# A change to a kernel

A Trainium2 kernel in raw Bass. Each change is traced through the code before it is run; then its result is given, and at the end why.

## The inputs

From the reference program:

~~~python
kernel_name = 'mk_vit_tower_d1_tok_img512_r4_383f45'
~~~

The reference program's inputs, by name, type and shape:

~~~text
x: float32 [128, 3, 224, 224]
L0_tok_W: float32 [128, 2352]
L0_tok_b: float32 [128]
L0_tok_class_token: float32 [1, 128]
L0_tok_pos_embed: float32 [65, 128]
L0_attn_in_proj_w: float32 [128, 128]
L0_attn_conv_v_w: float32 [64, 1, 3]
L0_attn_conv_hs_w: float32 [64, 1, 3]
L0_attn_hs_proj_w: float32 [24, 64]
L0_attn_dt_proj_w: float32 [64, 8]
L0_attn_dt_proj_b: float32 [64]
L0_attn_A_log: float32 [64, 8]
L0_attn_D_param: float32 [64]
L0_attn_out_proj_w: float32 [128, 128]
L0_ffn_w_gating: float32 [128, 6]
L0_ffn_gamma: float32 [128]
L0_ffn_w1: float32 [6, 128, 512]
L0_ffn_w2: float32 [6, 512, 128]
~~~

## The kernel

This version passes the check below. Parts that the changes do not touch are left out, as marked.

~~~python
import concourse.bass as bass
from concourse import mybir
from concourse.alu_op_type import AluOpType as ALU
from contextlib import ExitStack
F32 = mybir.dt.float32
I32 = mybir.dt.int32
ACT = mybir.ActivationFunctionType
AX = mybir.AxisListType
ds = bass.ds
B, C, IMG = 128, 3, 224
NP, PATCH = 8, 28
K = C * PATCH * PATCH
D = 128
L = NP * NP + 1
G = 2
GB = B // G
HB = GB // 2
NS = 8
CH = D // 2
E = 6
# ... lines 21 to 23 left out
NC = (L - 1) // CL
# ... lines 25 to 28 left out
TT = 4
NT = 1 + NC * TT
NX = 40
LW = L * HB
XW = LW // 5
SD = 2
NSC = 32 // SD
SEQ = SD * NS
# ... lines 37 to 41 left out
RW = D + 2
NO_TOKEN = 1 << 20
T_TM, T_CM, T_IN = 5, 12, 17
NSP = 3
NU = 10
def tower(nc, x_main, x_rem, w_main, w_rem, tok_b, cls, pos, w_in, cw_v, cw_h, w_hs, w_dt, b_dt,
          a_log, d_par, w_out, w_gate, gamma, w1, w2, consts, out):
    ctx = ExitStack()
    with ctx:
        def sb(name, shape, dt=F32):
            return ctx.enter_context(nc.sbuf_tensor(name, shape, dt))
        def sem(name):
            return ctx.enter_context(nc.semaphore(name))
# ... lines 55 to 62 left out
        lhs_xd = sb("lhs_xd", [128, 128])
        lhs_dt = sb("lhs_dt", [128, 128])
        wo = sb("wo", [128, 4, D])
        wg = sb("wg", [128, E])
        atab = sb("atab", [128, 32 * NS])
        hT = sb("hT", [128, G * NC, TT, RW])
        hC = sb("hC", [128, G, RW])
        stage_a = sb("stage", [128, 2, CW])
        xn_a = sb("xn", [128, 2, TT, D])
        h2s_a = sb("h2s", [128, 2, TT, D])
        xnT_a = sb("xnT", [128, 2, CW])
# ... lines 74 to 76 left out
        stage, xn, h2s, xnT, bst, mv, ln = ([t[:, q] for q in range(2)] for t in (stage_a, xn_a, h2s_a, xnT_a, bst_a, mv_a, ln_a))
# ... lines 78 to 80 left out
        vh = sb("vh", [128, 2, L + 2, HB])
        vz = sb("vz", [128, LW])
        uz = sb("uz", [128, LW])
        deltaT = sb("deltaT", [128, LW])
        duT = sb("duT", [128, LW])
        xdT = sb("xdT", [128, LW])
        yT = sb("yT", [128, LW])
        tA = sb("tA", [128, 2, SEQ * L])
        tB = sb("tB", [128, 2, SEQ * L])
# ... lines 90 to 93 left out
        rt = sb("rt", [128, 6, NT * E])
# ... lines 95 to 100 left out
        ps = [ctx.enter_context(nc.psum_tensor(f"ps{i}", [128, 512], F32)) for i in range(8)]
# ... lines 102 to 104 left out
        psG = ps[7]
        xsd = nc.dram_tensor("expert_scratch", [G * NX * 128, RW], F32).ap()
        flat_ring = ring[:, :, :].rearrange("p a b -> p (a b)")
        w1_sb = flat_ring[:, 0:E * H]
        w2_sb = flat_ring[:, E * H:2 * E * H]
        o = 2 * E * H
        assert o + NU * (RW + D) <= SLOTS * SK * CW
        xs_sb = flat_ring[:, o:o + NU * RW].rearrange("p (a b) -> p a b", a=NU)
        ys_sb = flat_ring[:, o + NU * RW:o + NU * (RW + D)].rearrange("p (a b) -> p a b", a=NU)
        hid = [hid_a[:, 0, :], hid_a[:, 1, :]]
        hidT = [hidT_a[:, 0, :], hidT_a[:, 1, :]]
# ... lines 116 to 121 stand in the diff
        bcol, clscol, b2col, dcol, gcol, onecol, clsp = (col[:, i:i + 1] for i in (0, 1, 2, 3, 4, 5, 6))
        cwv, cwh = col[:, 8:11], col[:, 11:14]
        s_const = sem("s_const")
# ... lines 125 to 139 left out
        s_rstd = sem("s_rstd")
        s_xn = sem("s_xn")
        s_cm = sem("s_cm")
        s_xnT = sem("s_xnT")
        s_vh = sem("s_vh")
        s_vh_out = sem("s_vh_out")
        s_conv = sem("s_conv")
        s_silu = sem("s_silu")
        s_pm = sem("s_pm")
        s_pm_out = sem("s_pm_out")
# ... lines 150 to 155 stand in the diff
        s_op = sem("s_op")
        s_op_out = sem("s_op_out")
        s_h2 = sem("s_h2")
        s_h2_st = [sem(f"s_h2_st{i}") for i in range(2)]
        s_lg = sem("s_lg")
        s_lg_out = sem("s_lg_out")
        s_xnn = sem("s_xnn")
        s_mask = sem("s_mask")
        s_dl = sem("s_dl")
        s_ex = sem("s_ex")
# ... lines 166 to 168 left out
        s_xs = [sem(f"s_xs{i}") for i in range(NU // 2)]
# ... lines 170 to 177 left out
        s_add = [sem(f"s_add{i}") for i in range(NU // 2)]
        NCONST = 16 * 13
        block = ctx.enter_context(nc.Block())
        def over_chunks(eng, body, group_start):
            for g in range(G):
                group_start(g)
                body(NC * g, 0, g, 0)
                body(NC * g + 1, 1, g, 1)
# ... lines 186 to 191 stand in the diff
        def _(sp):
            n = 0
            def load(dst, src):
                sp.dma_start(dst, src).then_inc(s_const, 16)
            def constants():
# ... lines 197 to 201 left out
                for half in range(2):
# ... lines 203 to 207 left out
            def chunk(c, h, g, first):
                for s in range(SLOTS):
                    if not (g == 0 and first == 0):
                        sp.wait_ge(s_ring_used, (SLOTS + 1) * (c - 1) + s + 1)
                    sp.dma_start(ring[:, s, :], x_main[ds(c, 1), s, :, :].rearrange("o p f -> (o p) f")).then_inc(s_slot[s], 16)
# ... lines 213 to 216 left out
                sp.dma_start(ring_rem[:, h, :], x_rem[ds(c, 1), :, :].rearrange("o p f -> (o p) f")).then_inc(s_rem[h], 16)
            over_chunks(sp, chunk, lambda g: None)
            sp.wait_ge(s_ring_used, (SLOTS + 1) * G * NC)
            sp.dma_start(w1_sb.rearrange("p (e h) -> p e h", e=E), w1).then_inc(s_ew, 16)
            sp.dma_start(w2_sb.rearrange("p (e c d) -> p (e c) d", e=E, c=H // 128), w2).then_inc(s_ew, 16)
            for g in range(G):
                og = out[g * GB:(g + 1) * GB, 1:L, :].rearrange("b (j t r) d -> j r b t d", t=TT, r=2)
                for j in range(9):
                    m = 9 * g + j
                    sp.wait_ge(s_h2, m + 1)
                    if j == 0:
                        sp.dma_start(out[g * GB:(g + 1) * GB, 0, :], h2s[m % 2][0:GB, 0, :]).then_inc(s_h2_st[m % 2], 32)
                    else:
                        for r in range(2):
                            sp.dma_start(og[j - 1, r], h2s[m % 2][GB * r:GB * r + GB, :, :]).then_inc(s_h2_st[m % 2], 16)
                xs_v = xsd[g * NX * 128:(g + 1) * NX * 128, :].rearrange("(n t p) d -> n p t d", t=2, p=128)
                sp.wait_ge(s_scat, 16 * NT * (g + 1))
                for q in range(NU // 2):
                    if g > 0:
                        sp.wait_ge(s_add[q], 32 * (NX // NU) * g)
                    sp.dma_start(xs_sb[:, 2 * q:2 * q + 2, :], xs_v[q]).then_inc(s_xs[q], 16)
                with sp.Fori(1, NX // NU) as i:
                    for q in range(NU // 2):
                        sp.wait_ge(s_add[q], i * 32 + 32 * (NX // NU) * g)
                        sp.dma_start(xs_sb[:, 2 * q:2 * q + 2, :],
                                     xs_v[ds(i * (NU // 2) + q, 1)].rearrange("o p t d -> (o p) t d")).then_inc(s_xs[q], 16)
            for q in range(NU // 2):
                sp.wait_ge(s_add[q], 32 * (NX // NU) * G)
        @block.tensor
        def _(pe):
# ... lines 247 to 265 left out
            def to_channels(widths, q):
                for t, w in enumerate(widths):
                    m = pe.transpose(psB[:, t * 128:t * 128 + w], xn[q][0:w, t, :], ident[0:w, 0:w])
                m.then_inc(s_cm, 1)
            def in_proj(n, width):
                pe.wait_ge(s_xnT, n + 1)
                if not (type(n) is int and n == 0):
                    pe.wait_ge(s_vh_out, n)
# ... lines 274 to 280 left out
            def unit_1(n, c):
                pe.wait_ge(s_tok_out, c + 1)
                pe.wait_ge(s_xn, n)
                to_tokens(stage[0], [128] * TT)
            def unit_2(n):
                pe.wait_ge(s_xn, n + 1)
                pe.wait_ge(s_xnT, n)
                to_channels([128] * TT, 0)
            def scan_projection(g, i):
                k = 10 * g + i
                if k >= 2:
# ... lines 292 to 298 stand in the diff
                if g > 0 or first >= 2:
                    pe.wait_ge(s_tok_out, c - 1)
                for t in range(KT):
                    if t == T_TM:
                        if g == 0 and first == 0:
                            pe.wait_ge(s_const, NCONST)
                            pe.wait_ge(s_init, 3)
                            to_tokens(hC[:, 0, :], [128])
# ... lines 307 to 327 left out
            pe.wait_ge(s_silu, 1)
            chunk(NC + 2, 0, 1, 2, {**{1 + k: k for k in range(5)}, **{7 + k: 5 + k for k in range(5)}})
            chunk(NC + 3, 1, 1, 3)
            with pe.Fori(NC // 2 + 2, NC) as i:
# ... lines 332 to 336 left out
            def out_step(g, i):
                m = 9 * g + i
                if i < 9:
                    nl, off = (1, 0) if i == 0 else (CL, (1 + CL * (i - 1)) * HB)
                    if m >= 2:
# ... lines 342 to 371 stand in the diff
                    if k % 2 == 0:
                        pe.wait_ge(s_xs[k // 2], (s - k) // NU * 16 + 16 * (NX // NU * g + 1) if type(s) is int
                                   else experts["pass"] * 16 + 16 * (NX // NU * g + 1))
                    if not (type(a) is int and a < 2):
                        pe.wait_ge(s_xp_out, a - 1)
                    pe.transpose(ps[k % 2][:, 0:128], xs_sb[:, k, 0:D], ident).then_inc(s_xp, 1)
                if do[1]:
                    b, q = a - 1, (k + 1) % 2
                    e = pe.value_load(texp[0:1, g, ds(s - 1, 1)], min_val=0, max_val=(E - 1) * H)
                    experts[(k - 1) % NU] = e
                    pe.wait_ge(s_xp_out, b + 1)
                    if not (type(b) is int and b < 2):
                        pe.wait_ge(s_hid, b - 1)
                    pe.matmul(ps[2 + q][:, :], xeT[q], w1_sb[:, ds(e, H)], start=True, stop=True).then_inc(s_up, 1)
                if do[2]:
                    b, q = a - 2, k % 2
                    pe.wait_ge(s_hid, b + 1)
                    if not (type(b) is int and b < 2):
                        pe.wait_ge(s_ht_out, b - 1)
                    for c in range(4):
                        mm = pe.transpose(ps[4 + q][:, c * 128:c * 128 + 128], hid[q][:, c * 128:c * 128 + 128], ident)
                    mm.then_inc(s_ht, 1)
                if do[3]:
                    b, q = a - 3, (k + 1) % 2
                    e = experts.get((k - 3) % NU)
                    if e is None:
                        e = pe.value_load(texp[0:1, g, ds(s - 3, 1)], min_val=0, max_val=(E - 1) * H)
                    pe.wait_ge(s_ht_out, b + 1)
                    if not (type(b) is int and b < 2):
                        pe.wait_ge(s_dn_out, b - 1)
                    for c in range(4):
                        mm = pe.matmul(ps[6 + q][:, 0:D], hidT[q][:, c * 128:c * 128 + 128],
                                       w2_sb[:, ds(e + c * D, D)], start=(c == 0), stop=(c == 3))
                    mm.then_inc(s_dn, 1)
            for g in range(G):
# ... lines 407 to 424 stand in the diff
                with pe.Fori(1, NX // NU) as i:
                    ex = {"pass": i}
                    for k in range(NU):
                        expert_step(g, i * NU + k, k, (1, 1, 1, 1), ex)
                ex = {}
                for k in range(3):
                    expert_step(g, NX + k, k, (0, k < 1, k < 2, 1), ex)
        @block.scalar
        def _(act):
            def ld(dst, src):
                act.dma_start(dst, src).then_inc(s_const_a, 16)
# ... lines 436 to 452 left out
            nc.scalar.drain()
            nc.scalar.mul(atab[:, :], atab[:, :], -1.0)
            nc.scalar.mul(b2col, b2col, 2.0).then_inc(s_init_a, 1)
            def norm(n, widths, src, q=0):
                act.wait_ge(s_rstd, n + 1)
                for t, w in enumerate(widths):
                    i = nc.scalar.activation(xn[q][0:w, t, :], src[0:w, t * D:(t + 1) * D], ACT.Identity,
                                             bias=ln[q][0:w, 3, t:t + 1], scale=ln[q][0:w, 2, t:t + 1])
                i.then_inc(s_xn, 1)
            def copy_cm(n, w, q=0):
                act.wait_ge(s_cm, n + 1)
                nc.scalar.activation(xnT[q][:, 0:w], psB[:, 0:w], ACT.Copy).then_inc(s_xnT, 1)
            def unit(n, dst, w):
                act.wait_ge(s_vh, n + 1)
                nc.scalar.activation(dst, psV[:, :].rearrange("p (k f) -> p k f", k=2)[:, :, 0:w], ACT.Copy).then_inc(s_vh_out, 1)
# ... lines 468 to 470 left out
            nc.scalar.drain()
# ... lines 472 to 474 left out
            def unit_of(c, g, first):
                if first == 0:
                    pos0 = (2 + CL * (NC - 1)) * HB
                else:
                    if first == 1 and g == 1:
                        act.wait_ge(s_conv, 1)
# ... lines 481 to 483 left out
            def chunk(c, h, g, first):
                if not (g == 0 and first == 0):
                    norm(c, [128] * TT, psA)
                    copy_cm(c, CW)
                    unit_of(c, g, first)
                copy_hT(c)
            def copy_hT(c):
                act.wait_ge(s_tok_out, c + 1)
                nc.scalar.activation(hT[:, ds(c, 1), :, 0:D].rearrange("p o t f -> p (o t) f"),
                                     stage[0].rearrange("p (t f) -> p t f", t=TT), ACT.Copy).then_inc(s_hT, 1)
            zf = tA[:, :, :].rearrange("p a b -> p (a b)")
# ... lines 495 to 504 stand in the diff
                        nc.scalar.activation(yT[:, sl], psM[(10 * g + i) % 2][:, 0:XW], ACT.Copy).then_inc(s_pm_out, 1)
# ... lines 506 to 521 stand in the diff
                zv = xsd.bitcast(I32).rearrange("(p r) d -> p (r d)", p=128)
                FW = G * NX * RW
                for o1 in range(0, FW, 1024):
                    w = min(1024, FW - o1)
                    act.dma_start(zv[:, o1:o1 + w], fill[:, 0:w]).then_inc(s_zero, 16)
            nc.scalar.drain()
# ... lines 528 to 530 left out
            with act.Fori(1, NC // 2) as i:
                chunk(i * 2, 0, 0, 2)
                chunk(i * 2 + 1, 1, 0, 2)
            fill_scratch()
            chunk(NC, 0, 1, 0)
            chunk(NC + 1, 1, 1, 1)
# ... lines 537 to 545 stand in the diff
            copy_hT(c)
            chunk(NC + 3, 1, 1, 3)
            decay(0, 0)
            decay(1, 1)
            with act.Fori(NC // 2 + 2, NC) as i:
                for k in range(2):
                    c, ks = i * 2 + k, i * (2 * NSP) + (NSP * k + 2 - (NC // 2 + 2) * 2 * NSP)
                    norm(c, [128] * TT, psA)
                    copy_cm(c, CW)
                    decay(ks, (NSP * k) % 2)
                    unit_of(c, 1, 4)
                    decay(ks + 1, (NSP * k + 1) % 2)
                    copy_hT(c)
                    decay(ks + 2, (NSP * k) % 2)
            norm(16, [128] * TT, psA)
            copy_cm(16, CW)
            unit(16, vhf[:, :, (2 + CL * (NC - 1)) * HB:(2 + CL * NC) * HB], CL * HB)
            for ks in range(4 * NSP + 2, NSC):
# ... lines 564 to 569 stand in the diff
                    if u >= 2:
                        act.wait_ge(s_h2_st[u % 2], 32 * (u // 2))
# ... lines 572 to 583 stand in the diff
                    act.wait_ge(s_xp, a + 1)
                    nc.scalar.activation(xeT[k % 2], ps[k % 2][:, 0:128], ACT.Copy, scale=gcol).then_inc(s_xp_out, 1)
                if do[1]:
                    q = (k + 1) % 2
                    act.wait_ge(s_up, a)
                    nc.scalar.activation(hid[q], ps[2 + q][:, :], ACT.Gelu).then_inc(s_hid, 1)
                if ht and do[2]:
# ... lines 591 to 618 stand in the diff
        def _(dve):
            def dr():
                nc.vector.drain()
            nc.vector.memset(lhs_xd[:, :], 0.0)
            nc.vector.memset(lhs_dt[:, :], 0.0)
# ... lines 624 to 626 left out
            dr()
# ... lines 628 to 633 left out
            nc.vector.tensor_tensor(clsp, clscol, posT[:, 0:1], ALU.mult).then_inc(s_init, 1)
            dr()
            nc.vector.tensor_copy(hC[:, :, 0:128], col[:, 6:7].rearrange("p (o f) -> p o f", o=1).broadcast_to([128, G, 128])).then_inc(s_init, 1)
            def stats(n, widths, src, q=0):
                for t, w in enumerate(widths):
                    nc.vector.bn_stats(bst[q][0:w, t, :], src[0:w, t * D:(t + 1) * D])
                dr()
                for t, w in enumerate(widths):
                    i = nc.vector.bn_aggr(mv[q][0:w, t, :], bst[q][0:w, t, :])
                i.then_inc(s_stat, 1)
            def unit_stats(c):
                dve.wait_ge(s_tm, c + 1)
                stats(c, [128] * TT, psA)
            def chunk(c, h, g, first):
                if not (g == 0 and first == 0):
                    unit_stats(c)
                evacuate(c, h, g)
            def evacuate(c, h, g):
# ... lines 652 to 654 left out
                pv = posT[:, ds(c * CL + (1 - g * NC * CL), CL)].rearrange("p (l o) -> p l o", o=1).broadcast_to([128, CL, GB])
                nc.vector.scalar_tensor_tensor(
# ... lines 657 to 677 stand in the diff
            def scan_prep(g):
                dve.wait_ge(s_sp, g + 1)
                nc.vector.tensor_scalar(duT[:, :], ef, 1.0, -1.0, ALU.add, ALU.add)
                dr()
                nc.vector.tensor_tensor(duT[:, :], ef, duT[:, :], ALU.subtract)
                dr()
                nc.vector.tensor_tensor(duT[:, :], duT[:, :], deltaT[:, :], ALU.add)
                dr()
# ... lines 686 to 720 stand in the diff
            chunk(0, 0, 0, 0)
            chunk(1, 1, 0, 1)
            with dve.Fori(1, NC // 2) as i:
                chunk(i * 2, 0, 0, 2)
# ... lines 725 to 731 stand in the diff
            prep_xd(0)
            evacuate(NC + 2, 0, 1)
# ... lines 734 to 736 left out
            with dve.Fori(NC // 2 + 2, NC) as i:
                for k in range(2):
                    unit_stats(i * 2 + k)
                    for j in range(NSP * k, NSP * k + NSP):
                        o1 = j - (NC // 2 + 2) * 2 * NSP
                        scan(i * (2 * NSP) + o1, j % 2, i * (2 * NSP * SD) + o1 * SD)
                    evacuate(i * 2 + k, k, 1)
            dve.wait_ge(s_tm, 17)
            stats(16, [128] * TT, psA)
            for ks in range(4 * NSP, NSC):
                scan(ks, ks % 2, ks * SD)
# ... lines 748 to 753 stand in the diff
                    if m >= 2:
                        dve.wait_ge(s_tm, m + 16)
                    if i == 0:
                        nc.vector.tensor_tensor(stage[m % 2][:, 0:w], psT[m % 2][:, 0:w], hC[:, g, 0:w], ALU.add).then_inc(s_op_out, 1)
                    else:
# ... lines 759 to 780 stand in the diff
            def over_e(ap):
                return ap.rearrange("p (t o) -> p t o", o=1).broadcast_to([128, NT, E])
            def route(g):
                e8 = cst[:, C_E8:C_E8 + E]
                e8b = e8.rearrange("p (o e) -> p o e", o=1).broadcast_to([128, NT, E])
                dr()
                nc.vector.tensor_reduce(r1[:, 0, :], lg[:, :, :], AX.X, ALU.max)
                dr()
                nc.vector.tensor_tensor(v3(1), lg[:, :, :], over_e(r1[:, 0, :]), ALU.is_ge)
                nc.vector.tensor_tensor(v3(2), lg[:, :, :], over_e(r1[:, 0, :]), ALU.subtract).then_inc(s_dl, 1)
# ... lines 791 to 797 left out
                nc.vector.memset(rt[GB:128, 0, 0:E], 0.0).then_inc(s_mask, 1)
                dve.wait_ge(s_ex, g + 1)
# ... lines 800 to 855 left out
                dr()
                nc.vector.tensor_scalar(slot[:, g, :], r1[:, 7, :], float(g * NX * 128), None, ALU.add).then_inc(s_route, 1)
            def expert_step(g, s, k, do, ht):
                a = s + g * NX
                if ht and do[0]:
                    dve.wait_ge(s_ht, a - 1)
                    nc.vector.tensor_copy(hidT[k % 2], ps[4 + k % 2][:, :]).then_inc(s_ht_out, 1)
                if do[1]:
                    j = (k - 3) % NU
                    dve.wait_ge(s_dn, a - 2)
# ... lines 866 to 890 stand in the diff
                    scan_end(1)
        @block.gpsimd
        def _(pool):
            def norm(n, nt, second, q=0):
                pool.wait_ge(s_stat, n + 1)
                v = slice(0, nt)
                ln, mv = ln_a[:, q], mv_a[:, q]
                nc.gpsimd.tensor_tensor(ln[:, 0, v], mv[:, v, 1], epsT[:, v], ALU.add)
                nc.gpsimd.tensor_scalar(ln[:, 1, v], mv[:, v, 0], -1.0, None, ALU.mult)
                nc.gpsimd.drain()
                nc.gpsimd.tensor_tensor(ln[:, 2, v], ln[:, 0, v], mhalf[:, v], ALU.pow)
                nc.gpsimd.drain()
                i = nc.gpsimd.tensor_tensor(ln[:, 3, v], ln[:, 1, v], ln[:, 2, v], ALU.mult)
                if second:
                    nc.gpsimd.tensor_tensor(ln[:, 4, v], ln[:, 2, v], ln[:, 2, v], ALU.mult)
                    nc.gpsimd.drain()
                    nc.gpsimd.tensor_tensor(ln[:, 4, v], ln[:, 4, v], mv[:, v, 1], ALU.mult)
                    nc.gpsimd.drain()
                    nc.gpsimd.tensor_scalar(ln[:, 4, v], ln[:, 4, v], EPS, None, ALU.add)
                    nc.gpsimd.drain()
                    i = nc.gpsimd.tensor_tensor(ln[:, 5, v], ln[:, 4, v], mhalf[:, v], ALU.pow)
                i.then_inc(s_rstd, 1)
            dv = deltaT[:, :].rearrange("p (l d) -> p d l", d=32)
# ... lines 914 to 920 stand in the diff
                    r = nc.gpsimd.tensor_tensor(t4[:, i, :, 1:L], d1, a1, ALU.mult)
                r.then_inc(s_expo, 1)
            last_token = nc.gpsimd.to_reg(B * L - 1)
            pool.wait_ge(s_init, 1)
            norm(0, 1, False)
            norm(1, TT, False)
            with pool.Fori(2, NC) as n:
                norm(n, TT, False)
            for n in range(NC, NC + 4):
                norm(n, TT, False)
# ... lines 931 to 943 left out
            for g in range(G):
# ... lines 945 to 949 left out
                for t in range(NT):
                    src = hC[0:GB, g, :] if t == 0 else hT[:, NC * g + (t - 1) // TT, (t - 1) % TT, :]
                    idx = slot[0:GB, g, 0:1] if t == 0 else slot[:, g, t:t + 1]
                    nc.gpsimd.indirect_dma_start(out=xsd, out_offset=bass.IndirectOffsetOnAxis(ap=idx, axis=0),
                                                 in_=src, in_offset=None).then_inc(s_scat, 16)
                for q in range(2):
                    pool.wait_ge(s_h2_st[q], 32 * ((9 * (g + 1) - q + 1) // 2))
                def add(a, k):
                    pool.wait_ge(s_dn_out, a + 1)
                    nc.gpsimd.nop(nofuse=True)
                    nc.gpsimd.indirect_dma_start(out=out.rearrange("b l d -> (b l) d"),
# ... lines 961 to 982 stand in the diff
    import concourse.bacc as bacc
    from concourse.bass_utils import run_bass_kernel_spmd as run
# ... lines 985 to 987 left out
    x = a["x"].reshape(G, GB, C, NP, PATCH, NP, PATCH).transpose(2, 4, 6, 0, 3, 5, 1).reshape(K, B * (L - 1))
# ... lines 989 to 1021 left out
~~~

## The check

Each version is built for the chip and then run in the instruction-level simulator with its race detector on. The run must end, and the outputs must be finite and agree with the reference within bounds. A version can fail by a data race, a semaphore race, a deadlock, NaN or inf, wrong values, a read of memory that it has not written, or a refusal by the build. The simulator fills memory that was never written with NaN and refuses most reads of bytes that still belong to an earlier tile.

## Change 1, to the kernel above

~~~diff
--- before.py
+++ after.py
@@ -116,6 +116,12 @@
         xeT = [xeT_a[:, 0, :], xeT_a[:, 1, :]]
         fill = yT[:, 0:1024].bitcast(I32)
         NZ = -(-G * NX * RW // 1024)
+        vz_g = [vz[:, :], vh[:, 0, 1:L + 1, :].rearrange("p l b -> p (l b)")]
+        uz_g = [uz[:, :], vh[:, 1, 1:L + 1, :].rearrange("p l b -> p (l b)")]
+        tA_b = [tA[:, 0, :], tA[:, 1, :], vz[:, 0:SEQ * L]]
+        tB_b = [tB[:, 0, :], tB[:, 1, :], vz[:, SEQ * L:2 * SEQ * L]]
+        N_OUT = 14
+        NPRE = NSC - NSP * (NX // NU)
         ident = cst[:, C_ID:C_ID + 128]
         ones_sq = cst[:, C_ONE:C_ONE + 128]
         tri = cst[:, C_TRI:C_TRI + 128]
@@ -150,6 +156,7 @@
         s_sp = sem("s_sp")
         s_du = sem("s_du")
         s_expo = sem("s_expo")
+        s_expo_d = sem("s_expo_d")
         s_decay = sem("s_decay")
         s_scan = sem("s_scan")
         s_y = sem("s_y")
@@ -186,6 +193,9 @@
                 with eng.Fori(1, NC // 2) as i:
                     body(i * 2 + NC * g, 0, g, 2)
                     body(i * 2 + (NC * g + 1), 1, g, 2)
+        PROJ_AT = {9: (0, 1), 10: (2, 3), 11: (4,), 12: (5, 6, 7), 13: (8, 9)}
+        def scan_parts(k):
+            return [divmod(n, 4) for n in range(4 * NSP) if n * NU // (4 * NSP) == k]
         def widths_of(j):
             return [GB] if j == 0 else [128] * TT
         @block.sync
@@ -292,7 +302,7 @@
                     pe.wait_ge(s_pm_out, k - 1)
                 if i == 5:
                     pe.wait_ge(s_pm_out, k)
-                src, lhs = (uz, lhs_xd) if i < 5 else (yT, lhs_dt)
+                src, lhs = (uz_g[g], lhs_xd) if i < 5 else (yT, lhs_dt)
                 pe.matmul(psM[k % 2][:, 0:XW], lhs[:, :], src[:, (i % 5) * XW:(i % 5 + 1) * XW],
                           start=True, stop=True).then_inc(s_pm, 1)
             def chunk(c, h, g, first, between={}):
@@ -342,30 +352,30 @@
                         pe.wait_ge(s_op_out, m - 1)
                     dst = psT[m % 2][:, 0:nl * GB].rearrange("p (l b) -> p l b", b=GB)
                     for half in range(2):
-                        for k, src in enumerate((vz, uz)):
+                        for k, src in enumerate((vz_g[g], uz_g[g])):
                             mm = pe.matmul(dst[:, :, HB * half:HB * half + HB], wo[:, 2 * half + k, :],
                                            src[:, off:off + nl * HB], start=(k == 0), stop=(k == 1))
                     mm.then_inc(s_op, 1)
-                if i >= 3:
-                    u = m - 3
-                    pe.wait_ge(s_xnT, u + 18)
-                    if u >= 1:
-                        pe.wait_ge(s_lg_out, u)
-                    for t, wd in enumerate(widths_of(i - 3)):
-                        mm = pe.matmul(psG[0:wd, t * 8:t * 8 + E], xnT[u % 2][:, t * 128:t * 128 + wd], wg[:, :],
-                                       start=True, stop=True)
-                    mm.then_inc(s_lg, 1)
                 if 1 <= i < 10:
                     u = m - 1
                     pe.wait_ge(s_op_out, u + 1)
                     if u >= 1:
                         pe.wait_ge(s_h2, u)
                     to_tokens(stage[u % 2], widths_of(i - 1))
-                if 2 <= i < 11:
-                    u = m - 2
+                if 3 <= i < 12:
+                    u = m - 3
                     pe.wait_ge(s_xn, u + 18)
                     pe.wait_ge(s_xnT, u + 17)
-                    to_channels(widths_of(i - 2), u % 2)
+                    to_channels(widths_of(i - 3), u % 2)
+                if 4 <= i < 13:
+                    u = m - 4
+                    pe.wait_ge(s_xnT, u + 18)
+                    if u >= 1:
+                        pe.wait_ge(s_lg_out, u)
+                    for t, wd in enumerate(widths_of(i - 4)):
+                        mm = pe.matmul(psG[0:wd, t * 8:t * 8 + E], xnT[u % 2][:, t * 128:t * 128 + wd], wg[:, :],
+                                       start=True, stop=True)
+                    mm.then_inc(s_lg, 1)
             def expert_step(g, s, k, do, experts):
                 a = s + g * NX
                 if do[0]:
@@ -407,18 +417,19 @@
                 if g == 1:
                     pe.wait_ge(s_dn_out, NX)
                 pe.wait_ge(s_y, g + 1)
-                for i in range(12):
+                for i in range(N_OUT):
                     out_step(g, i)
+                    if g == 0:
+                        if i == 9:
+                            pe.wait_ge(s_silu, 2)
+                        for k in PROJ_AT.get(i, ()):
+                            scan_projection(1, k)
+                pe.wait_ge(s_pm_out, 20)
                 pe.wait_ge(s_mask, g + 1)
                 pe.matmul(psM[0][:, 0:NT * E], tri, rt[:, 0, :], start=True, stop=True)
                 pe.matmul(psM[1][:, 0:NT * E], ones_sq, rt[:, 0, :], start=True, stop=True).then_inc(s_rank, 1)
                 pe.wait_ge(s_ew, 32)
                 pe.wait_ge(s_route, g + 1)
-                if g == 0:
-                    pe.wait_ge(s_silu, 2)
-                    for i in range(10):
-                        scan_projection(1, i)
-                    pe.wait_ge(s_pm_out, 20)
                 ex = {}
                 for s in range(NU):
                     expert_step(g, s, s, (1, s >= 1, s >= 2, s >= 3), ex)
@@ -495,10 +506,10 @@
             ef = tB[:, :, :].rearrange("p a b -> p (a b)")
             def silus(g):
                 act.wait_ge(s_conv, g + 1)
-                nc.scalar.activation(vz[:, :], vz[:, :], ACT.Silu)
-                nc.scalar.activation(uz[:, :], uz[:, :], ACT.Silu).then_inc(s_silu, 1)
-            def projections(g, i0):
-                for i in range(i0, i0 + 5):
+                nc.scalar.activation(vz_g[g], (vz[:, :], zf)[g], ACT.Silu)
+                nc.scalar.activation(uz_g[g], (uz[:, :], ef)[g], ACT.Silu).then_inc(s_silu, 1)
+            def projections(g, which):
+                for i in which:
                     act.wait_ge(s_pm, 10 * g + i + 1)
                     sl = slice((i % 5) * XW, (i % 5 + 1) * XW)
                     if i < 5:
@@ -506,16 +517,21 @@
                     else:
                         nc.scalar.activation(zf[:, sl], psM[(10 * g + i) % 2][:, 0:XW], ACT.Identity,
                                              bias=b2col).then_inc(s_pm_out, 1)
-            def softplus(g):
+            def softplus(g, between=lambda: None):
                 nc.scalar.drain()
                 nc.scalar.activation(ef, zf, ACT.Abs)
+                between()
                 nc.scalar.drain()
                 nc.scalar.activation(ef, ef, ACT.Exp, scale=-1.0)
                 nc.scalar.drain()
                 nc.scalar.activation(deltaT[:, :], ef, ACT.Ln, bias=onecol).then_inc(s_sp, 1)
             def decay(ks, q):
                 act.wait_ge(s_expo, ks + 1)
-                v = tA[:, q, :].rearrange("p (s l) -> p s l", l=L)[:, :, 1:L]
+                v = tA_b[q].rearrange("p (s l) -> p s l", l=L)[:, :, 1:L]
+                nc.scalar.activation(v, v, ACT.Exp).then_inc(s_decay, 1)
+            def decay_beside(i, j):
+                act.wait_ge(s_expo, i * NSP + (NSC + j + 1))
+                v = tA_b[j].rearrange("p (s l) -> p s l", l=L)[:, :, 1:L]
                 nc.scalar.activation(v, v, ACT.Exp).then_inc(s_decay, 1)
             def fill_scratch():
                 act.wait_ge(s_zero_set, 1)
@@ -537,9 +553,9 @@
             silus(0)
             act.wait_ge(s_zero, 16 * NZ)
             c = NC + 2
-            projections(0, 0)
+            projections(0, range(5))
             norm(c, [128] * TT, psA)
-            projections(0, 5)
+            projections(0, range(5, 10))
             copy_cm(c, CW)
             softplus(0)
             unit_of(c, 1, 2)
@@ -564,6 +580,14 @@
                 decay(ks, ks % 2)
             def out_step(g, i):
                 m = 9 * g + i
+                if 3 <= i < 12:
+                    u, widths = m - 3, widths_of(i - 3)
+                    if u >= 2:
+                        act.wait_ge(s_xnn, u - 1)
+                    norm(u + 17, widths, h2s[u % 2].rearrange("p t d -> p (t d)"), u % 2)
+                if 4 <= i < 13:
+                    u = m - 4
+                    copy_cm(u + 17, sum(widths_of(i - 4)), u % 2)
                 if 1 <= i < 10:
                     u, widths = m - 1, widths_of(i - 1)
                     act.wait_ge(s_tm, u + 18)
@@ -572,12 +596,6 @@
                     nc.scalar.activation(h2s[u % 2][0:widths[0], 0:len(widths), :],
                                          psA[0:widths[0], 0:len(widths) * D].rearrange("p (t d) -> p t d", d=D),
                                          ACT.Copy).then_inc(s_h2, 1)
-                if 2 <= i < 11:
-                    u, widths = m - 2, widths_of(i - 2)
-                    if u >= 2:
-                        act.wait_ge(s_xnn, u - 1)
-                    norm(u + 17, widths, h2s[u % 2].rearrange("p t d -> p (t d)"), u % 2)
-                    copy_cm(u + 17, sum(widths), u % 2)
             def expert_step(g, s, k, do, ht):
                 a = s + g * NX
                 if do[0]:
@@ -591,28 +609,38 @@
                     act.wait_ge(s_ht, a - 1)
                     nc.scalar.activation(hidT[k % 2], ps[4 + k % 2][:, :], ACT.Copy).then_inc(s_ht_out, 1)
             for g in range(G):
-                for i in range(12):
+                def route_exp():
+                    act.wait_ge(s_dl, g + 1)
+                    nc.scalar.activation(rt[:, 2, :], rt[:, 2, :], ACT.Exp).then_inc(s_ex, 1)
+                for i in range(N_OUT):
                     out_step(g, i)
-                act.wait_ge(s_dl, g + 1)
-                nc.scalar.activation(rt[:, 2, :], rt[:, 2, :], ACT.Exp).then_inc(s_ex, 1)
+                    if g == 0:
+                        if i == 6:
+                            silus(1)
+                        if i == 9:
+                            act.wait_ge(s_y, 1)
+                        projections(1, PROJ_AT.get(i, ()))
                 if g == 0:
-                    silus(1)
-                    act.wait_ge(s_y, 1)
-                    projections(1, 0)
-                    projections(1, 5)
-                    softplus(1)
-                def half(g, s0, k0, flags):
-                    for k in range(k0, k0 + NU // 2):
-                        expert_step(g, s0 + (k - k0), k, flags(k), g == 0)
-                decays = (lambda ks: (decay(ks, 0), decay(ks + 1, 1))) if g == 0 else (lambda ks: None)
-                first = lambda k: (1, k >= 1, k >= 2)
-                for h in range(2):
-                    decays(NSC + 2 * h)
-                    half(g, h * (NU // 2), h * (NU // 2), first)
-                with act.Fori(1, NX // NU) as i:
-                    for h in range(2):
-                        decays(i * 4 + (NSC + 2 * h))
-                        half(g, i * NU + h * (NU // 2), h * (NU // 2), lambda k: (1, 1, 1))
+                    softplus(1, route_exp)
+                    for n in range(NPRE):
+                        act.wait_ge(s_expo_d, n + 1)
+                        v = tA_b[(n - NPRE) % 3].rearrange("p (s l) -> p s l", l=L)[:, :, 1:L]
+                        nc.scalar.activation(v, v, ACT.Exp).then_inc(s_decay, 1)
+                    decay_beside(0, 0)
+                    decay_beside(0, 1)
+                else:
+                    route_exp()
+                def expert_pass(i, flags, last=False):
+                    for k in range(NU):
+                        expert_step(g, i * NU + k, k, flags(k), g == 0)
+                        if g == 0 and k == 1:
+                            decay_beside(i, 2)
+                        if g == 0 and k in (4, 8) and not last:
+                            decay_beside(i + 1, (4, 8).index(k))
+                expert_pass(0, lambda k: (1, k >= 1, k >= 2))
+                with act.Fori(1, NX // NU - 1) as i:
+                    expert_pass(i, lambda k: (1, 1, 1))
+                expert_pass(NX // NU - 1, lambda k: (1, 1, 1), last=True)
                 for k in range(2):
                     expert_step(g, NX + k, k, (0, k < 1, 1), g == 0)
         @block.vector
@@ -657,21 +685,23 @@
                     out=stage[0].rearrange("p (l b) -> p l b", b=GB),
                     in0=psT[h][:, :].rearrange("p (l b) -> p l b", b=GB), scalar=bcol, in1=pv,
                     op0=ALU.add, op1=ALU.mult).then_inc(s_tok_out, 1)
-            def conv(g):
-                dve.wait_ge(s_vh_out, NC * g + NC + 1)
-                for tap in range(3):
-                    for kind, (dst, w) in enumerate(((vz, cwv), (uz, cwh))):
-                        src = vh[:, kind, tap:tap + L, :].rearrange("p l b -> p (l b)")
-                        if tap == 0:
-                            i = nc.vector.tensor_scalar(dst[:, :], src, w[:, 0:1], None, ALU.mult)
-                        else:
-                            i = nc.vector.scalar_tensor_tensor(out=dst[:, :], in0=src, scalar=w[:, tap:tap + 1],
-                                                               in1=dst[:, :], op0=ALU.mult, op1=ALU.add)
-                    if tap < 2:
-                        dr()
-                i.then_inc(s_conv, 1)
             zf = tA[:, :, :].rearrange("p a b -> p (a b)")
             ef = tB[:, :, :].rearrange("p a b -> p (a b)")
+            def conv_part(g, n):
+                tap, kind = divmod(n, 2)
+                dst, w = ((vz, uz), (zf, ef))[g][kind][:, :], (cwv, cwh)[kind]
+                src = vh[:, kind, tap:tap + L, :].rearrange("p l b -> p (l b)")
+                if n == 0:
+                    dve.wait_ge(s_vh_out, NC * g + NC + 1)
+                if tap == 0:
+                    i = nc.vector.tensor_scalar(dst, src, w[:, 0:1], None, ALU.mult)
+                else:
+                    if kind == 0:
+                        dr()
+                    i = nc.vector.scalar_tensor_tensor(out=dst, in0=src, scalar=w[:, tap:tap + 1],
+                                                       in1=dst, op0=ALU.mult, op1=ALU.add)
+                if n == 5:
+                    i.then_inc(s_conv, 1)
             def prep_xd(g):
                 dve.wait_ge(s_pm_out, 10 * g + 5)
                 nc.vector.transpose(xdT[:, :], yT[:, :])
@@ -686,35 +716,51 @@
                 nc.vector.scalar_tensor_tensor(out=zf, in0=zf, scalar=0.0, in1=duT[:, :], op0=ALU.max, op1=ALU.add)
                 dr()
                 nc.vector.transpose(deltaT[:, :], zf)
-                nc.vector.tensor_tensor(ef, zf, uz[:, :], ALU.mult)
+                nc.vector.tensor_tensor(ef, zf, uz_g[g], ALU.mult)
                 dr()
                 i = nc.vector.memset(tA[:, :, :].rearrange("p a (s l) -> p (a s) l", l=L)[:, :, 0:1], 0.0)
                 if g == 0:
                     i.then_inc(s_scan, 2)
+                else:
+                    nc.vector.memset(tA_b[2].rearrange("p (s l) -> p s l", l=L)[:, :, 0:1], 0.0)
                 nc.vector.transpose(duT[:, :], ef).then_inc(s_du, 1)
                 dr()
             duv = duT[:, :].rearrange("p (l d) -> p d l", d=32)
             xdv = xdT[:, :].rearrange("p (l r) -> p r l", r=32)
             yv = yT[:, :].rearrange("p (l d) -> p d l", d=32)
-            def scan(ks, q, d0):
-                t4 = tB[:, q, :].rearrange("p (d n l) -> p d n l", d=SD, n=NS)
+            def scan_part(n, ks, q, d0):
+                t4 = tB_b[q].rearrange("p (d n l) -> p d n l", d=SD, n=NS)
                 du4 = duv[:, ds(d0, SD), :].rearrange("p d (o l) -> p d o l", o=1).broadcast_to([128, SD, NS, L])
                 b4 = xdv[:, 8:16, :].rearrange("p (o n) l -> p o n l", o=1).broadcast_to([128, SD, NS, L])
                 c4 = xdv[:, 16:24, :].rearrange("p (o n) l -> p o n l", o=1).broadcast_to([128, SD, NS, L])
-                nc.vector.tensor_tensor(t4, du4, b4, ALU.mult)
-                dr()
-                dve.wait_ge(s_decay, ks + 1)
-                nc.vector.tensor_tensor_scan(tB[:, q, :], tA[:, q, :], tB[:, q, :], 0.0, ALU.mult, ALU.add).then_inc(s_scan, 1)
-                dr()
-                nc.vector.tensor_tensor(t4, t4, c4, ALU.mult)
-                dr()
-                nc.vector.tensor_reduce(yv[:, ds(d0, SD), :], tB[:, q, :].rearrange("p (d n l) -> p d l n", d=SD, n=NS),
-                                        AX.X, ALU.add)
+                if n == 0:
+                    nc.vector.tensor_tensor(t4, du4, b4, ALU.mult)
+                    return
+                dr()
+                if n == 1:
+                    dve.wait_ge(s_decay, ks + 1)
+                    nc.vector.tensor_tensor_scan(tB_b[q], tA_b[q], tB_b[q], 0.0, ALU.mult, ALU.add).then_inc(s_scan, 1)
+                if n == 2:
+                    nc.vector.tensor_tensor(t4, t4, c4, ALU.mult)
+                if n == 3:
+                    nc.vector.tensor_reduce(yv[:, ds(d0, SD), :], tB_b[q].rearrange("p (d n l) -> p d l n", d=SD, n=NS),
+                                            AX.X, ALU.add)
+            def scan(ks, q, d0):
+                for n in range(4):
+                    scan_part(n, ks, q, d0)
+            def expo(n):
+                t4 = tA_b[(n - NPRE) % 3].rearrange("p (d n l) -> p d n l", d=SD, n=NS)
+                for i in range(SD):
+                    d1 = deltaT[:, :].rearrange("p (l d) -> p d l", d=32)[:, SD * n + i:SD * n + i + 1, 1:L].broadcast_to([128, NS, L - 1])
+                    a1 = atab[:, :].rearrange("p (d n) -> p d n", n=NS)[:, SD * n + i:SD * n + i + 1, :].rearrange(
+                        "p o n -> p n o").broadcast_to([128, NS, L - 1])
+                    r = nc.vector.tensor_tensor(t4[:, i, :, 1:L], d1, a1, ALU.mult)
+                r.then_inc(s_expo_d, 1)
             def scan_end(g):
                 dr()
                 nc.vector.transpose(zf, yT[:, :])
                 dr()
-                nc.vector.scalar_tensor_tensor(out=uz[:, :], in0=uz[:, :], scalar=dcol, in1=zf,
+                nc.vector.scalar_tensor_tensor(out=uz_g[g], in0=uz_g[g], scalar=dcol, in1=zf,
                                                op0=ALU.mult, op1=ALU.add).then_inc(s_y, 1)
             dve.wait_ge(s_tm, 1)
             stats(0, [128], psA)
@@ -725,7 +771,8 @@
                 chunk(i * 2 + 1, 1, 0, 2)
             chunk(NC, 0, 1, 0)
             unit_stats(NC + 1)
-            conv(0)
+            for n in range(6):
+                conv_part(0, n)
             evacuate(NC + 1, 1, 1)
             unit_stats(NC + 2)
             dve.wait_ge(s_init_a, 1)
@@ -748,6 +795,10 @@
             scan_end(0)
             def out_step(g, i):
                 m = 9 * g + i
+                if 2 <= i < 11:
+                    u = m - 2
+                    dve.wait_ge(s_h2, u + 1)
+                    stats(u + 17, widths_of(i - 2), h2s[u % 2].rearrange("p t d -> p (t d)"), u % 2)
                 if i < 9:
                     w = sum(widths_of(i))
                     dve.wait_ge(s_op, m + 1)
@@ -759,22 +810,18 @@
                         nc.vector.tensor_tensor(stage[m % 2].rearrange("p (t f) -> p t f", t=TT),
                                                 psT[m % 2][:, :].rearrange("p (t f) -> p t f", t=TT),
                                                 hT[:, NC * g + i - 1, :, 0:D], ALU.add).then_inc(s_op_out, 1)
-                if 1 <= i < 10:
-                    u = m - 1
-                    dve.wait_ge(s_h2, u + 1)
-                    stats(u + 17, widths_of(i - 1), h2s[u % 2].rearrange("p t d -> p (t d)"), u % 2)
-                if 2 <= i < 11:
-                    u = m - 2
+                if 3 <= i < 12:
+                    u = m - 3
                     dve.wait_ge(s_xn, u + 18)
-                    for t, wd in enumerate(widths_of(i - 2)):
-                        dst = hC[0:wd, g, 0:D] if i == 2 else hT[:, NC * g + i - 3, t, 0:D]
+                    for t, wd in enumerate(widths_of(i - 3)):
+                        dst = hC[0:wd, g, 0:D] if i == 3 else hT[:, NC * g + i - 4, t, 0:D]
                         r = nc.vector.tensor_scalar(dst, xn[u % 2][0:wd, t, :], ln[u % 2][0:wd, 5, t:t + 1], None, ALU.mult)
                     r.then_inc(s_xnn, 1)
-                if i >= 3:
-                    u, wd = m - 3, widths_of(i - 3)
+                if 5 <= i < 14:
+                    u, wd = m - 5, widths_of(i - 5)
                     dve.wait_ge(s_lg, u + 1)
                     src = psG[0:wd[0], 0:8 * len(wd)].rearrange("p (t e) -> p t e", e=8)[:, :, 0:E]
-                    t0 = 0 if i == 3 else 1 + TT * (i - 4)
+                    t0 = 0 if i == 5 else 1 + TT * (i - 6)
                     nc.vector.tensor_copy(lg[0:wd[0], t0:t0 + len(wd), :], src).then_inc(s_lg_out, 1)
             def v3(i):
                 return rt[:, i, :].rearrange("p (t e) -> p t e", e=E)
@@ -866,25 +913,30 @@
                     nc.vector.tensor_scalar(ys_sb[:, j, :], ps[6 + (k + 1) % 2][:, 0:D], xs_sb[:, j, D:D + 1], None,
                                             ALU.mult).then_inc(s_dn_out, 1)
             for g in range(G):
-                for i in range(12):
+                for i in range(N_OUT):
                     out_step(g, i)
+                    if g == 0 and i < 6:
+                        conv_part(1, i)
+                    if g == 0 and i == 12:
+                        prep_xd(1)
                 route(g)
                 if g == 0:
-                    conv(1)
-                    prep_xd(1)
                     scan_prep(1)
-                scans = (lambda i, h: [scan(i * 4 + (NSC + 2 * h + q), q, i * (4 * SD) + (2 * h + q) * SD) for q in range(2)]
-                         ) if g == 0 else (lambda i, h: None)
-                def half(s0, k0, flags):
-                    for k in range(k0, k0 + NU // 2):
-                        expert_step(g, s0 + (k - k0), k, flags(k), g == 1)
-                for h in range(2):
-                    scans(0, h)
-                    half(h * (NU // 2), h * (NU // 2), lambda k: (k >= 2, k >= 3))
+                    for n in range(3):
+                        expo(n)
+                    for n in range(NPRE):
+                        scan(NSC + n, (n - NPRE) % 3, n * SD)
+                        if n + 3 < NPRE:
+                            expo(n + 3)
+                def expert_pass(i, flags):
+                    for k in range(NU):
+                        expert_step(g, i * NU + k, k, flags(k), g == 1)
+                        if g == 0:
+                            for j, n in scan_parts(k):
+                                scan_part(n, i * NSP + (NSC + NPRE + j), j, i * (NSP * SD) + (NPRE + j) * SD)
+                expert_pass(0, lambda k: (k >= 2, k >= 3))
                 with dve.Fori(1, NX // NU) as i:
-                    for h in range(2):
-                        scans(i, h)
-                        half(i * NU + h * (NU // 2), h * (NU // 2), lambda k: (1, 1))
+                    expert_pass(i, lambda k: (1, 1))
                 for k in range(3):
                     expert_step(g, NX + k, k, (k < 2, 1), g == 1)
                 if g == 0:
@@ -914,7 +966,9 @@
             av = atab[:, :].rearrange("p (d n) -> p d n", n=NS)
             def expo(ks, q, d0):
                 pool.wait_ge(s_scan, ks + 1)
-                t4 = tA[:, q, :].rearrange("p (d n l) -> p d n l", d=SD, n=NS)
+                expo_into(tA_b[q], d0)
+            def expo_into(buf, d0):
+                t4 = buf.rearrange("p (d n l) -> p d n l", d=SD, n=NS)
                 for i in range(SD):
                     d1 = dv[:, ds(d0 + i, 1), 1:L].broadcast_to([128, NS, L - 1])
                     a1 = av[:, ds(d0 + i, 1), :].rearrange("p o n -> p n o").broadcast_to([128, NS, L - 1])
@@ -961,22 +1015,25 @@
                                                  out_offset=bass.IndirectOffsetOnAxis(ap=xs_sb[:, k, D + 1:D + 2].bitcast(I32), axis=0),
                                                  in_=ys_sb[:, k, :], in_offset=None, bounds_check=last_token,
                                                  oob_is_err=False, compute_op=ALU.add).then_inc(s_add[k // 2], 16)
+                def expo_beside(i, j):
+                    pool.wait_ge(s_scan, i * NSP + (NSC + NPRE + j))
+                    expo_into(tA_b[j], i * (NSP * SD) + (NPRE + j) * SD)
                 if g == 0:
                     pool.wait_ge(s_du, 2)
-                def expos(i, h):
-                    if g == 0:
-                        for q in range(2):
-                            expo(i * 4 + (NSC + 2 * h + q), q, i * (4 * SD) + (2 * h + q) * SD)
-                expos(0, 0)
-                expos(0, 1)
-                for a in range(2):
-                    add(g * NX + a, a)
-                with pool.Fori(1, NX // NU) as i:
-                    for h in range(2):
-                        expos(i, h)
-                        for k in range(5 * h - 8, 5 * h - 3):
-                            add(i * NU + (g * NX + k), k % NU)
-                for a in range(NX - 8, NX):
+                    for j in range(NSP):
+                        expo_beside(0, j)
+                LAG = 5
+                def expert_pass(i, first=False, last=False):
+                    for k in range(NU):
+                        if not (first and k < LAG):
+                            add(i * NU + (g * NX + k - LAG), (k - LAG) % NU)
+                        if g == 0 and k in (1, 5, 8) and not last:
+                            expo_beside(i + 1, (1, 5, 8).index(k))
+                expert_pass(0, first=True)
+                with pool.Fori(1, NX // NU - 1) as i:
+                    expert_pass(i)
+                expert_pass(NX // NU - 1, last=True)
+                for a in range(NX - LAG, NX):
                     add(g * NX + a, a % NU)
 def kernel(**inputs):
     import numpy as np
~~~

### Trace

1. The diff, hunk by hunk.
- Aliases: `vz_g[1]`, `uz_g[1]` are `vh[:, 0/1, 1:L+1, :]`; `tA_b[2]`, `tB_b[2]` are two pieces of `vz`; `N_OUT=14`, `NPRE`.
- New semaphore `s_expo_d`. `PROJ_AT`, `scan_parts`.
- PE: projection source `uz_g[g]`; out_step reordered (channels at i-3, logits at i-4); g=1 projections moved into the out loop.
- ACT: silus(1) reads zf/ef and writes vh; projections by list; `softplus(between)`; `decay_beside`; out_step reordered; `expert_pass`.
- DVE: `conv_part`, `scan_part`, `expo`, out_step lags, expert pass.
- Pool: `expo_into`, `expo_beside`, LAG 5.

2. Sizes. L=65, HB=32, LW=2080, XW=416, SEQ=16, SEQ*L=1040, so tA and tB are 2080 wide each. `vz` is 2080 = 2*1040, so `tA_b[2]` and `tB_b[2]` fill it exactly. `vh[:,0,1:L+1,:]` is 65*32=2080. NSC=16, NX//NU=4, NSP=3, NPRE=16-12=4. Scans of group 1 are 4 prelude plus 12 in passes, which equals 16.

3. Does conv for g=1 overwrite live data? conv_part(1, n) writes zf (tA) and ef (tB) during g=0 out steps i=0..5. Scan users of tA/tB for group 0 end with scan_end(0), which writes zf and precedes on DVE. `scan_end` reads zf in its last instruction with no `dr()` before conv_part(1,0) writes zf; out_step(0,0) stands between, and same-engine reads run in order ahead of a later write. Pool expo of group 0 and ACT decay were waited through `s_decay`. conv reads vh of group 1: `s_vh_out >= 17`, ACT unit(16), is waited at n=0. Closed.

4. Does conv chain order itself? n=0 tap0 kind0, n=1 tap0 kind1, n=2 `dr()` then kind 0, n=3 kind 1: its ef was written at n=1, before the `dr()` at n=2. n=4 `dr()` covers n=2 and n=3. n=5's ef from n=3 is covered by that same drain. Increment s_conv on n=5; n=4's zf completes earlier in a strict FIFO engine, and the increment on n=5 was the same form in the earlier conv. Final s_conv = 2.

5. silus(1) at ACT i=6 waits `s_conv >= 2`, reads zf, ef, writes vh rows 1..65. conv's reads of vh precede by s_conv. Is any writer of vh pending? ACT units are earlier. Other reader: none of group 0, which uses vz and uz. DVE conv_part(1,5) runs after DVE out_step(0,5). ACT at i=6 first does out_step(0,6), needing s_h2 chain items; DVE progress to i=5 needs ACT at u=3 (h2 at ACT i=4). No cycle: DVE out_step(5) needs s_h2 >= 4, done by ACT at i=4; s_op 6 and s_xn 17+3 from ACT i=5 (u=2), s_lg 1. ACT reaches those before i=6.

6. projections(1) on ACT. PE at i=9 waits `s_silu >= 2`, then scan_projection(1,0..1), src vh. psM tiles: k=10,11; which banks? psM is in left-out lines; it must not coincide with psT/psA/psB/psG, or else out steps collide. psM, psT, psV definitions are at lines 102-104. psG = ps[7]. There are eight banks: psA, psB, psG, two psT, two psM need seven; psV for the units is two banks ("(p k f)" with k=2 over `psV[:, :]`, width [:,:,0:w], CL*HB = 8*... ). With CL=4 (NC=16, L-1=64): w=128, so psV is one bank with k=2, f=256. That makes eight names at one bank each if psM is two of its own. The deciding lines are left out; chunk(NC+2) already interleaves group 0's projections psM with chunk psA/psB/psT/psV, so psM cannot share with these while both are live: chunk NC+2 uses psT[h], psA, psB, psV. psM[0/1] could share with psT of the other half or psG. With psT two banks both active by neighbouring chunks, psM sharing psG is possible: 1+1+1+2+1+2 = 8 with psV separate, so a layout without sharing exists. The verdict does not rest on it.

7. yT usage. projections i<5 write yT on ACT; scan_end(0) reads yT on DVE, and `s_y >= 1` is waited on ACT at i=9 before. yT also backs `fill` for scratch zeroing, finished by `s_zero`. Projections i>=5 write zf: silus(1) on ACT read zf earlier, in order. prep_xd(1) at DVE i=12 waits `s_pm_out >= 15`, which ACT i=11 supplies. Projection 5 on PE waits `s_pm_out >= 15`.

8. PE/ACT/DVE cycle over i=9..13. PE i=9: `s_silu` 2 from ACT i=6. ACT i=6 out_step needs s_tm for u=5, PE i=6. Fine. PE projection k=12 (i=10, entry 2) waits `s_pm_out >= 11`-ish, ACT i=9 drains 0,1 after its out_step(9): norm u=6 needs s_rstd 24, from Pool, from stats u=6 at DVE i=8; copy_cm u=5 needs PE i=8; h2 u=8 needs PE i=9 to_tokens, before the projections. PE i=10 out_step: to_channels u=7 waits `s_xn >= 25`, given at ACT i=10 start, norm u=7, which needs `s_xnn >= 6`: DVE i=8 (u=5). ACT i=10 comes after projections(1,(0,1)) issued by PE i=9. PE i=10 logits u=6 needs `s_xnT >= 24` (ACT i=10 copy_cm u=6, PE i=9 channels). No loop. PE i=11: (4,), k=14; i=12 five needs `s_pm_out` 15 from ACT i=11, given after its out_step: norm u=8 needs DVE i=10 stats. Closed. PE i=13 logits u=9? Range 4<=i<13 ends at u=8. ACT i=12 copy_cm u=8 needs channels at PE i=11. DVE copies lg u=8 at i=13, after prep_xd(1) at i=12, waiting on ACT i=11 only.

9. h2s and xn hazards. h2s[u%2] rewritten at ACT i=u+1 for u; prior reader stats u-2 on DVE. ACT reads h2s of u-2 in norm at i=u+1, first in the same step, ahead of the write; norm waited s_rstd, hence stats done. Store waited via s_h2_st. Within ACT, norm(u) reads h2s written two steps earlier, with s_rstd transitively ordering it. xn[u%2]: norm u overwrites xn of u-2; PE to_channels u-2 must be done: ACT norm u waits only `s_xnn >= u-1`, the DVE reader. PE reader: at ACT i=u+3, the previous step's copy_cm at i=u+2 handled u-2, waiting s_cm. That closes it. Stage[m%2]: DVE i=m writes; PE to_tokens m-2 at i=m-1: DVE waits `s_tm >= m+16`, i.e. token m-2 is count m+16. Closed. xnT[u%2]: copy_cm u overwrites u-2, whose logits must finish; PE channels u at i=u+3 precede logits u-1 and follow logits u-2 (i=u+2), FIFO, and s_cm increments after. psB reuse waits `s_xnT >= u+17`. psA: to_tokens waits `s_h2 >= u`.

10. ln/mv/bst by q: stats u at DVE i=u+2 rewrite mv used by Pool norm u-2. Pool wrote ln u-2, ACT norm u-2 waited; DVE xnn u-2 waited `s_xn` at i=u+1, earlier. Pool's norm(u) overwrites ln[q] rows read by ACT norm u-2 and DVE xnn u-2 (ln row 5). Pool waits s_stat u, whose increment follows DVE i=u+1's xnn(u-2) in order. Closed by the DVE order. Cross group: m continues to 9; u=9's stats at g=1 i=2, hT/hC are per group. Group-1 norm u=9 waits `s_xnn >= 8`.

11. softplus(1, route_exp): abs zf into ef; conv's ef was read by silus earlier on the same engine. `s_dl` waited by ACT after the Abs; DVE route needs `lg`, all done. rt is read by PE via `s_mask`; PE waits `s_pm_out >= 20` before overwriting psM[0]. Route needs `s_ex`, which route_exp supplies. scan_prep(1) on DVE waits `s_sp >= 2`.

12. scan_prep(1): writes tA heads, and `tA_b[2]` in vz. Readers of vz: PE out steps of g=0; DVE consumed `s_op` up to 9 in out_step. vz is free. `deltaT` transpose then expo reads deltaT after `dr()`. `s_du` 2 to Pool: the increment is on the transpose after the memsets and deltaT. Expo n=0..2 buffers (n-4)%3 = 2,0,1; n=3 buffer 0. Scan n: buffers 2,0,1,0; expo(3) into buffer 0 is issued where n+3<4, i.e. after scan 0, which used buffer 2. Step 13 corrects this.

13. Correction: in Python (3-4)%3 is 2, so expo(3) uses buffer 2, which scan 0 has just finished on DVE. ACT's decay of n=3 waits `s_expo_d >= 4`. Closed.

14. Counts. `s_scan`: 2+16=18 after group 0, 22 after the prelude. `expo_beside(0,0)` waits 20, so prelude n=1 (buffer 0) is done; j=1 waits 21 (n=2, buffer 1); j=2 waits 22 (n=3, buffer 2); (1,0) waits 23, the first beside scan. `s_decay` order on ACT: four prelude, (0,0), (0,1), then per pass (i,2), (i+1,0), (i+1,1), matching DVE's `i*3+20+j+1`. `s_expo` waits run from 17. Last scan: i=3, j=2 gives d0=30, rows 30..31.

15. Do the passes lock? `scan_parts` gives k=0:(0,0),(0,1); k=4:(1,1); k=7:(2,1). Pool k=1 of pass i needs scan (i,0), DVE k=0; k=5 needs DVE k=4, which needs PE step 4; k=8 needs DVE k=7. PE step 8 needs adds of slots 8, 9 from Pool k=3, 4, ahead of k=5. ACT k=4 and k=8 wait on Pool k=1 and k=5, which wait on DVE k=0 and k=4; both need only earlier ACT steps. It drains; the tail adds tiles 35..39.

16. scan_end(1) writes zf and `uz_g[1]` after every scan consumed its decay; PE waits `s_y >= 2`. Forecast: no fault found. The riskiest access is Pool filling `tA_b[j]`, including the vz alias, closed by `s_scan >= i*NSP + (NSC + NPRE + j)` and, for vz's former readers, DVE's `s_op` wait. Residual doubt lies in the omitted bank assignments.

Verdict before the run: it passes the check (chance of passing: 83 in 100).

### Result

The version failed with a data race.

~~~text
RaceCondition: Single-core race (core 0)
WRITE(h2s) without proper synchronization with prior op READ(h2s) which is Activation instruction #188, but this WRITE is only synchronized with Activation instructions through #187.
Prior Instruction I-4265 : ACT Activation wait:S[s_rstd]>=18 out=[dt.float32@xn_set:[[1024, 64], [1, 128]]] in=[dt.float32@h2s_set:[[1024, 64], [1, 128]], dt.float32@ln_set+12:[[48, 64], [1, 1]], dt.float32@ln_set+8:[[48, 64], [1, 1]], 0] func=ActivationFunctionType.Identity  update:S[s_xn]++1
Current Instruction I-4268 : ACT Activation wait:S[s_h2_st0]>=32 out=[dt.float32@h2s_set:[[1024, 128], [1, 512]]] in=[dt.float32@ps2_set:[[512, 128], [1, 512]], 0, 1, 0] func=ActivationFunctionType.Copy  update:S[s_h2]++1
~~~

## Trying a fix

The prior op, I-4265, waits `s_rstd>=18`: it is `norm(17)`, so u = 0, reading `h2s[0]` and raising `s_xn`. The current op, I-4268, waits `s_h2_st0>=32`, so it is the copy for u = 2, writing `h2s[0]`. Both now stand in ACT `out_step(0, 3)`. Step 9 saw that order and took program order as enough; the waits before the write prove ACT only through #187, not read #188. Before the change `norm` and `copy_cm` for u = 0 stood in step 2, and `copy_cm`'s `s_cm` wait, behind PE's `s_xn` wait, proved the read done. Moving `norm` to i - 3 and `copy_cm` to i - 4 lost that proof. The write needs the completion of `norm(u + 15)`, which is `s_xn >= u + 16`. Waiting there keeps the new lags. No other printed reordering on ACT lacks such a proof.

~~~diff
--- before.py
+++ after.py
@@ -594,4 +594,5 @@
                     if u >= 2:
                         act.wait_ge(s_h2_st[u % 2], 32 * (u // 2))
+                        act.wait_ge(s_xn, u + 16)
                     nc.scalar.activation(h2s[u % 2][0:widths[0], 0:len(widths), :],
                                          psA[0:widths[0], 0:len(widths) * D].rearrange("p (t d) -> p t d", d=D),
~~~

For u = 2 the wait is 18, exactly what I-4265 raises `s_xn` to; every later u waits for the norm two tiles back, in both groups. That norm is already issued on ACT and depends on nothing behind the wait, so no cycle forms. The remaining risk is a fault hidden behind this early stop: the three-buffer decays, the scan parts or the left-out bank assignments. Their printed counts and orders recount cleanly. Chance of passing: 84 in 100.

The patched version passed the check.

The pass confirms that waiting for the earlier norm's completion orders the `h2s` rewrite, and that no further fault shows in the check; the patched version was not run on a chip. The patch cures the fault and keeps the new lags. A `nc.scalar.drain()` at that place, as `softplus` uses, would also order the pair.

## Why change 1 failed

The deciding rule comes from the message: a prior conflicting op on the same Activation engine needs proven completion, and issue order is not that proof. Whether a chip is harmed is unclear: the Trainium skill's page on PSUM gives ScalarE a strict FIFO queue, and the same-engine hazard measured on its VectorE page is a read after a write, not this write after a read.

The trace in hindsight. Step 9 closed the pair with "first in the same step, ahead of the write", which took issue order for completion. Its "s_rstd transitively ordering it" concerns events before the read.

Listing the waits between `norm(u + 17, ...)` and the write at i=3 would have shown it: `s_tm`, then `s_h2_st`, neither downstream of that norm's `s_xn`. The `s_tm` wait looks like cover, but PE issues those token transposes before it waits for the norm.

Step 3 used the same false rule, "same-engine reads run in order ahead of a later write". Its finding stands for another reason: DVE `out_step(0, 0)` waits `s_op`, and PE issues that work only after `s_y`, which `scan_end` increments. Step 7's "in order" for zf likewise needs the chain `s_silu`, `s_pm`, which the code has. Step 11's "earlier on the same engine" for ef likewise has that chain, and also the `nc.scalar.drain()` at the start of `softplus`, which stands before the Abs.

Step 6's "With CL=4 (NC=16, L-1=64): w=128" is false: `out_step` covers the 64 positions in eight chunk steps per group, so CL=8, NC=8 and w=256, which still fits the 256-wide halves of `psV`. The verdict did not rest on it.

To carry over. When a software pipeline's stages are respaced, check each buffer that one engine both reads and rewrites: a wait downstream of an increment raised by the read or by a later compute instruction of that engine, or a drain, must stand between the read and the write. Ask which wait the moved stage used to supply.
